# A change to a kernel

A Trainium2 kernel in raw Bass. Each change is traced through the code before it is run; then its result is given, and at the end why.

## The inputs

From the reference program:

~~~python
kernel_name = 'mk_flamingo_gated_d2_seqx_r4_9b6004'
~~~

The reference program's inputs, by name, type and shape:

~~~text
x: float32 [8, 256, 512]
ctx_2048: float32 [8, 256, 512]
g_xattn: float32 [2]
g_ffn: float32 [2]
L0_xattn_q_w: float32 [512, 512]
L0_xattn_q_b: float32 [512]
L0_xattn_k_w: float32 [512, 512]
L0_xattn_k_b: float32 [512]
L0_xattn_v_w: float32 [512, 512]
L0_xattn_v_b: float32 [512]
L0_xattn_k_img_w: float32 [512, 512]
L0_xattn_k_img_b: float32 [512]
L0_xattn_v_img_w: float32 [512, 512]
L0_xattn_v_img_b: float32 [512]
L0_xattn_o_w: float32 [512, 512]
L0_xattn_o_b: float32 [512]
L0_xattn_norm_q_w: float32 [512]
L0_xattn_norm_k_w: float32 [512]
L0_xattn_norm_k_img_w: float32 [512]
L0_ffn_w_gate: float32 [2048, 512]
L0_ffn_w_up: float32 [2048, 512]
L0_ffn_w_down: float32 [512, 2048]
L0_ffn_ln_weight: float32 [2048]
L1_xattn_Wq: float32 [512, 2048]
L1_xattn_Wk: float32 [512, 2048]
L1_xattn_Wv: float32 [512, 2048]
L1_xattn_Wo: float32 [2048, 512]
L1_ffn_ln1_w: float32 [512]
L1_ffn_ln2_w: float32 [512]
L1_ffn_kv_d_w: float32 [512, 128]
L1_ffn_q_d_w: float32 [512, 128]
L1_ffn_k_u_w: float32 [128, 256]
L1_ffn_v_u_w: float32 [128, 512]
L1_ffn_q_u_w: float32 [128, 256]
L1_ffn_rope_k_w: float32 [512, 256]
L1_ffn_rope_q_w: float32 [128, 256]
L1_ffn_o_w: float32 [512, 512]
L1_ffn_sh_gate: float32 [512, 256]
L1_ffn_sh_up: float32 [512, 256]
L1_ffn_sh_down: float32 [256, 512]
L1_ffn_r_gate: float32 [7, 512, 256]
L1_ffn_r_up: float32 [7, 512, 256]
L1_ffn_r_down: float32 [7, 256, 512]
L1_ffn_router_w: float32 [512, 7]
L1_ffn_router_b: float32 [7]
~~~

## The kernel

This version passes the check below. Parts that the changes do not touch are left out, as marked.

~~~python
from contextlib import ExitStack
import numpy as np
import concourse.bass as bass
from concourse import mybir
ALU = mybir.AluOpType
ACT = mybir.ActivationFunctionType
AX = mybir.AxisListType
F32 = mybir.dt.float32
F32R = mybir.dt.float32r
BF16 = mybir.dt.bfloat16
F16 = mybir.dt.float16
I32 = mybir.dt.int32
U32 = mybir.dt.uint32
P = 128
BATCH, SEQ, D = 8, 256, 512
TOK = BATCH * SEQ
TILES = TOK // P
TB = SEQ // P
C = D // P
NH = 16
# ... lines 21 to 36 left out
class Chain:
    def __init__(self, eng, sem, begun):
        self.eng, self.sem, self.begun, self.base, self.n = eng, sem, begun, 0, 0
    def turn(self, base):
        self.base, self.n = base, 0
# ... lines 42 to 44 left out
    def wait(self):
        self.eng.wait_ge(self.sem, self.base + self.n)
# ... lines 47 to 56 left out
class Picks:
    def __init__(self, nc, ctx):
        def sb(name, shape, dt=F32):
            return ctx.enter_context(nc.sbuf_tensor(f"picks_{name}", shape, dt, side="right"))
        self.pick, self.share, self.spread = sb("pick", [P, C, P], F32R), sb("share", [P, 2, D // NH]), sb("spread", [P, 2, P])
PER_WEIGHT = 8
class Handed:
    def __init__(self, nc, ctx, w_dram, banks):
        self.base = nc.sbuf_base
# ... lines 66 to 68 left out
        self.s_ps = banks
        self.w_dram = w_dram
        self.wq_dram = nc.dram_tensor("wq_scratch", (3, P, PER_WEIGHT * 1024), BF16, kind="Internal").ap()
class FirstTiles:
# ... lines 73 to 82 left out
        def sem(name):
            return nc.alloc_semaphore(f"b_{name}")
# ... lines 85 to 89 left out
        def place(name, shape, dt=F32):
# ... lines 91 to 106 left out
        self.base = base
# ... lines 108 to 174 left out
    def silu(self, act, n, k):
# ... lines 176 to 181 left out
        act.activation(self.sg[:, k % 2, :], self.g_ps[:, k % 2, :], ACT.Silu,
                       scale=self.gate_scale[:, n // 2 % 2, n % 2:n % 2 + 1]).then_inc(self.sg_done, 1)
# ... lines 184 to 187 left out
class Attention:
    def __init__(self, nc, ctx, tag, ident, units, s_ps):
        self.ident, self.units = ident[:, :], units
        def sb(name, shape, dt=F32):
            return ctx.enter_context(nc.sbuf_tensor(f"{tag}_{name}", shape, dt))
        self.prob = sb("prob", [P, 2, 4, SEQ])
        self.prob_hi, self.prob_lo = (sb(n, [P, TB, 4, SEQ], F32R) for n in ("prob_hi", "prob_lo"))
        self.neg_peak, self.mass, self.inv_mass = (sb(n, [P, 2, 4]) for n in ("neg_peak", "mass", "inv_mass"))
        self.s_ps = s_ps
        self.t_ps = ctx.enter_context(nc.psum_tensor(f"{tag}_t_ps", [P, TB, 512], F32))
        self.o_ps = ctx.enter_context(nc.psum_tensor(f"{tag}_o_ps", [P, 2, 512], F32))
        def sem(name):
            return nc.alloc_semaphore(f"{tag}_{name}")
        self.s_ready, self.peak_found, self.peak_done, self.exp_done = sem("s_ready"), sem("peak_found"), sem("peak_done"), sem("exp_done")
# ... lines 202 to 204 left out
    def scores(self, pe, b, u, q_of, k_of):
        n = b * self.units + u
        for j in range(4):
# ... lines 208 to 210 left out
            if j % 2 == 1:
                mm.then_inc(self.s_ready, 1)
    def find_peak(self, dve, b, u):
        n = b * self.units + u
        for half in range(2):
            js = slice(2 * half, 2 * half + 2)
            dve.wait_ge(self.s_ready, 2 * n + (half + 1))
            dve.tensor_reduce(self.neg_peak[:, u % 2, js], self.s_ps[:, js, :], AX.X, ALU.max, negate=True).then_inc(self.peak_done, 1)
    def exponentials(self, act, b, u):
        n = b * self.units + u
        act.wait_ge(self.t_ready, at(b, TB * self.units, TB * (u - 1)))
        for j in range(4):
            if j % 2 == 0:
                act.wait_ge(self.peak_done, 2 * n + (j // 2 + 1))
# ... lines 225 to 276 left out
def image_attention(nc, x_res, ident, begun, x_dram, ctx_t, w_t, rows, gate, handed, picks, early, early_gate, early_ln):
    tag = "a"
    HD = D // NH
# ... lines 280 to 284 left out
    PIECE = 1024
# ... lines 286 to 289 left out
    with ExitStack() as ctx:
        def sb(name, shape, dt=F32):
            return ctx.enter_context(nc.sbuf_tensor(f"{tag}_{name}", shape, dt))
        def sem(name):
            return nc.alloc_semaphore(f"{tag}_{name}")
# ... lines 295 to 300 left out
        row = sb("row", [P, 6, D])
# ... lines 302 to 316 left out
        neg_peak = sb("neg_peak", [P, TB, P])
        peak_t = sb("peak_t", [P, SEQ], F32R)
# ... lines 319 to 326 left out
        s_ps = handed.s_ps
# ... lines 328 to 338 left out
        blanked, picked, pick_done, spread_done = sem("blanked"), sem("picked"), sem("pick_done"), sem("spread_done")
# ... lines 340 to 343 left out
        s_ready, peak_done, st_ready, exp_done = sem("s_ready"), sem("peak_done"), sem("st_ready"), sem("exp_done")
# ... lines 345 to 380 left out
        def bank_of(name, s):
            return ring[:, use_of[name, s] % BANKS, :]
        def free_of(name, s):
            return ring_free[use_of[name, s] % BANKS]
        def await_ready(eng, name, s):
            eng.wait_ge(ring_ready, use_of[name, s] + 1)
        def await_free(eng, name, s):
            eng.wait_ge(free_of(name, s), use_of[name, s] // BANKS + 1)
        @block.sync
        def _(sp):
# ... lines 391 to 409 left out
            def load_piece(k):
# ... lines 411 to 416 left out
                cols = slice(n % PER_WEIGHT * PIECE, (n % PER_WEIGHT + 1) * PIECE)
                sp.dma_start(piece(k), handed.w_dram[n // PER_WEIGHT][:, cols]).then_inc(piece_in[r], 16)
            def store_piece(k):
                n = k - PIECES
                cols = slice(n % PER_WEIGHT * PIECE, (n % PER_WEIGHT + 1) * PIECE)
                sp.wait_ge(rounded, n + 1)
                sp.dma_start(handed.wq_dram[n // PER_WEIGHT][:, cols], piece(k).bitcast(BF16)[:, 0:PIECE]).then_inc(piece_out[buffer_of[k]], 16)
# ... lines 424 to 455 left out
        def _(pool):
# ... lines 457 to 473 left out
            pool.memset(neg_peak[:, :, :], 0.0).then_inc(blanked, 1)
            pool.memset(pick_f, 0.0).then_inc(blanked, 1)
            pool.memset(spread_f[:, :, :], 0.0).then_inc(blanked, 1)
            pool.memset(share[:, :, :], 1.0).then_inc(blanked, 1)
            pool.wait_ge(blanked, 4)
            for j in range(4):
                if j > 0:
                    pool.wait_ge(picked, C * j)
                for c in range(C):
                    pool.affine_select(out=pick_f[:, c, :], in_=pick_f[:, c, :], compare_op=ALU.not_equal, fill=1.0,
                                       base=-(HD * j + c), pattern=[[0, P]], channel_multiplier=1).then_inc(picked, 1)
            for r in range(2):
                for j in range(4):
                    mine = slice(HD * j, HD * (j + 1))
                    pool.affine_select(out=spread_f[:, r, mine], in_=spread_f[:, r, mine], compare_op=ALU.not_equal, fill=1.0,
                                       base=-(HD * j + r), pattern=[[0, HD]], channel_multiplier=1)
# ... lines 490 to 514 left out
        def _(pe):
# ... lines 516 to 557 left out
            def turn_peaks(i):
# ... lines 559 to 562 left out
                pe.wait_ge(peak_done, C * i + C)
                use("mt", i, emit)
            def scores(s, c):
# ... lines 566 to 570 left out
                else:
                    pe.wait_ge(peak_done, C * s + c)
                for t in range(TB):
                    tok = slice(t * P, (t + 1) * P)
                    for n, (q, k) in enumerate(((qt_hi, kt_lo), (qt_hi, kt_hi), (qt_lo, kt_hi))):
                        for j in range(4):
                            mine = slice(HD * j, HD * (j + 1))
                            mm = pe.matmul(s_ps[:, j, t, :], q[mine, c, tok], k[mine, c, :], start=n == 0, stop=n == 2)
                mm.then_inc(s_ready, 1)
            def turned_scores(i, c):
                if c == 0:
                    pe.wait_ge(pick_done, 1)
                    await_free(pe, "mt", i)
                else:
                    pe.wait_ge(exp_done, 2 * (C * i + c))
                for t in range(TB):
                    tok = slice(t * P, (t + 1) * P)
                    for n, (k, q) in enumerate(((kt_lo, qt_hi), (kt_hi, qt_hi), (kt_hi, qt_lo))):
                        for j in range(4):
                            mine = slice(HD * j, HD * (j + 1))
                            pe.matmul(s_ps[:, j, t, :], k[mine, c, tok], q[mine, c, :], start=n == 0, stop=False)
                    for j in range(4):
                        mine = slice(HD * j, HD * (j + 1))
# ... lines 594 to 609 left out
            def masses(i, h, r):
# ... lines 611 to 617 left out
                if r == 0:
                    pe.wait_ge(ring_free[use_of[f"m{h}", i] % BANKS], use_of[f"m{h}", i] // BANKS)
                    emit(bank_of(f"m{h}", i)).then_inc(mass_half, 1)
# ... lines 621 to 638 left out
            pe.wait_ge(blanked, 4)
# ... lines 640 to 722 left out
        def _(act):
# ... lines 724 to 730 left out
            def peaks(i):
                await_ready(act, "mt", i)
                if i > 0:
                    act.wait_ge(st_ready, C * i)
                act.activation(peak_t[:, :], bank_of("mt", i)[:, 0:SEQ], ACT.Copy).then_inc(free_of("mt", i), 1)
            def x_high(s, t):
# ... lines 737 to 739 left out
                act.activation(xt_hi[:, :, t * P:(t + 1) * P], chunks(bank_of(f"xt{t}", s)), ACT.Copy).then_inc(xt_hi_done, 1)
            def keys_high(s, t):
                await_ready(act, f"kt{t}", s)
                act.activation(kt_hi[:, :, t * P:(t + 1) * P], chunks(bank_of(f"kt{t}", s)), ACT.Copy).then_inc(kt_hi_done, 1)
            def queries_high(s, t):
                await_ready(act, f"qt{t}", s)
                act.activation(qt_hi[:, :, t * P:(t + 1) * P], chunks(bank_of(f"qt{t}", s)), ACT.Copy).then_inc(qt_hi_done, 1)
# ... lines 747 to 759 left out
            def exponentials(i, c):
# ... lines 761 to 770 left out
                for half in range(2):
                    js = slice(2 * half, 2 * half + 2)
                    act.activation(prob[:, n % 2, js], s_ps[:, js], ACT.Exp).then_inc(exp_done, 1)
# ... lines 774 to 783 left out
            def next_weights(i, place):
                for k in steps_of(i, place):
# ... lines 786 to 791 left out
                    else:
# ... lines 793 to 796 left out
                        act.activation(of, of, ACT.Identity, bias=shifts[:, 0:1], scale=inv_mean[:, w:w + 1]).then_inc(shifted, 1)
# ... lines 798 to 874 left out
        def _(dve):
# ... lines 876 to 925 left out
            def biased(name, s, to, n):
                await_ready(dve, name, s)
                dve.tensor_tensor(to, bank_of(name, s), row[:, n, :], ALU.add).then_inc(free_of(name, s), 1)
# ... lines 929 to 934 left out
            def low(name, s, t, to, high, done):
                dve.wait_ge(done, TB * s + t + 1)
                cols = slice(t * P, (t + 1) * P)
                dve.tensor_tensor(to[:, :, cols], chunks(bank_of(f"{name}{t}", s)), f32(high[:, :, cols]),
                                  ALU.subtract).then_inc(free_of(f"{name}{t}", s), 1)
            def find_peak(s, c):
                dve.wait_ge(s_ready, C * s + c + 1)
                if s > 0:
                    await_ready(dve, "mt", s - 1)
                dve.tensor_reduce(neg_peak[:, :, c::HD].rearrange("p t j -> p j t"), s_ps[:, :, :, :], AX.X, ALU.max,
                                  negate=True).then_inc(peak_done, 1)
            def invert(i, h):
# ... lines 947 to 949 left out
                dve.reciprocal(inv_mass[:, :], bank_of(f"m{h}", i)[:, 0:SEQ]).then_inc(free_of(f"m{h}", i), 1)
            def divide(i, h):
                await_ready(dve, f"n{h}", i)
                dve.wait_ge(o_raw_done, 2 * i + h + 1)
                dve.tensor_tensor(o_f[:, :, :], o_f[:, :, :], bank_of(f"n{h}", i).rearrange("p (r q) -> p r q", r=2),
                                  ALU.mult).then_inc(free_of(f"n{h}", i), 1)
            def add_to_x(i, t):
# ... lines 957 to 959 left out
                dve.scalar_tensor_tensor(x, bank_of(f"o{t}", i), gain[:, 0:1], x, ALU.mult, ALU.add).then_inc(free_of(f"o{t}", i), 1)
# ... lines 961 to 964 left out
            def first_tiles():
                dve.tensor_copy(early.ident_h[:, :], ident[:, :]).then_inc(early.ident_done, 1)
# ... lines 967 to 972 left out
            def mean_magnitudes():
                await_ready(dve, "mean", 0)
                dve.tensor_reduce(total[:, :], bank_of("mean", 0)[:, 0:PIECES].rearrange("p (w k) -> p w k", w=3), AX.X,
                                  ALU.add).then_inc(free_of("mean", 0), 1)
# ... lines 977 to 1065 left out
def quantised_ffn(nc, x_res, ident, begun, handed, early, cross, cross_w, ctx_t):
# ... lines 1067 to 1070 left out
    with ExitStack() as ctx:
        def sb(name, shape, dt=F32):
            return ctx.enter_context(nc.sbuf_tensor(f"b_{name}", shape, dt))
        def sem(name):
            return nc.alloc_semaphore(f"b_{name}")
# ... lines 1076 to 1111 left out
        def _(pool):
            def weight(n, k):
# ... lines 1114 to 1116 left out
                cols = quarter(k)
                pool.tensor_tensor(hw[:, n % 2, cols], h[n % 2][:, cols], lnw[:, cols], ALU.mult).then_inc(hw_done, 1)
# ... lines 1119 to 1177 left out
        def _(act):
# ... lines 1179 to 1183 left out
            def round_h(n):
# ... lines 1185 to 1187 left out
                act.activation(hq[:, :], hw[:, n % 2, :], ACT.Copy, scale=h_scale[:, n % 2:n % 2 + 1], bias=ROUND + HALF_BITS).then_inc(hq_done, 1)
# ... lines 1189 to 1316 left out
class CrossHanded:
    def __init__(self, nc, ctx, base_of_w, banks):
        def sb(name, shape, dt=F32):
            return ctx.enter_context(nc.sbuf_tensor(f"bc_{name}", shape, dt, side="right"))
        def sem(name):
            return nc.alloc_semaphore(f"c_{name}")
# ... lines 1323 to 1326 left out
        self.both = at_offset("ctx", [P, 2, C, SEQ], F32R, self.base_of_context)
# ... lines 1328 to 1331 left out
        self.s_ps = banks[:, 2:4, :, :].rearrange("p b t s -> p (b t) s")
# ... lines 1333 to 1339 left out
        base = self.base = nc.sbuf_top
# ... lines 1341 to 1410 left out
    def heads(self, pe, n, w, hi, lo, k):
        def emit(bank):
            for h in range(2):
                cols = slice((2 * k + h) * P, (2 * k + h + 1) * P)
# ... lines 1415 to 1427 left out
    def inputs_low(self, dve, s, t, of, free):
        tok = slice(t * P, (t + 1) * P)
        dve.wait_ge(self.xt_hi_done, TB * s + t + 1)
        dve.tensor_tensor(self.xt_lo[:, :, tok], chunks(of), f32(self.xt_hi[:, :, tok]), ALU.subtract).then_inc(free, 1)
# ... lines 1432 to 1436 left out
def cross_attention(nc, x_res, ident, begun, handed, kept, ctx_t, w_t, gate, latent_w, latent_ln):
    HD = 2048 // NH
# ... lines 1439 to 1445 left out
    with ExitStack() as ctx:
        def sb(name, shape, dt=F32):
            return ctx.enter_context(nc.sbuf_tensor(f"c_{name}", shape, dt))
        def sem(name):
            return nc.alloc_semaphore(f"c_{name}")
# ... lines 1451 to 1460 left out
        both, ctx_hi, ctx_lo, ctx_f = handed.both, handed.ctx_hi, handed.ctx_lo, handed.ctx_f
# ... lines 1462 to 1503 left out
        def bank_of(name, s):
            return ring[:, use_of[name, s] % 2, :]
        def free_of(name, s):
            return ring_free[use_of[name, s] % 2]
        def await_ready(eng, name, s):
            eng.wait_ge(ring_ready, use_of[name, s] + 1)
        def await_free(eng, name, s):
            eng.wait_ge(free_of(name, s), use_of[name, s] // 2 + 1)
# ... lines 1512 to 1594 left out
        def _(pe):
# ... lines 1596 to 1629 left out
            def turn_x(s, t):
                pe.wait_ge(xn_done, s)
                handed.turn_x(pe, use_of[f"xt{t}", s], t, ident)
# ... lines 1633 to 1638 left out
            def weigh(s):
                await_free(pe, "f4", s)
                await_free(pe, "f5", s)
                att.weigh(pe, s, lambda j, t: (v_hi[:, t, j * HD:(j + 1) * HD], v_lo[:, t, j * HD:(j + 1) * HD]),
# ... lines 1643 to 1648 left out
            def turn_rows(t):
                pe.wait_ge(scaled, 1)
                def emit(bank):
                    for c in range(C):
                        mm = pe.transpose(bank[:, c * P:(c + 1) * P], rows[:, t, c * P:(c + 1) * P], ident[:, :])
# ... lines 1654 to 1702 left out
        def _(act):
# ... lines 1704 to 1710 left out
            def inputs_high(s, t):
# ... lines 1712 to 1715 left out
                handed.inputs_high(act, s, t, bank_of(f"xt{t}", s))
            def front_high(s, k):
                await_ready(act, f"f{k}", s)
                act.activation(front(k)[0], bank_of(f"f{k}", s), ACT.Copy, scale=SCALE if k < 2 else 1.0).then_inc(front_hi_done, 1)
# ... lines 1720 to 1723 left out
            def first_rows():
                act.wait_ge(scales_done, 1)
                act.wait_ge(latent_lo_done, 2)
                for t in range(TB):
                    act.activation(rows[:, t, :], x_res[:, t, :], ACT.Identity, bias=handed.shift[:, t:t + 1],
                                   scale=handed.row_rstd[:, 0, t:t + 1]).then_inc(rows_done, 1)
            def turned_high():
                for t in range(TB):
                    await_ready(act, f"d{t}", LAST)
                    act.activation(xt_hi[:, :, t * P:(t + 1) * P], chunks(bank_of(f"d{t}", LAST)), ACT.Copy).then_inc(turned_hi_done, 1)
# ... lines 1734 to 1737 left out
            for s in TURNS:
# ... lines 1739 to 1769 left out
                if s == LAST:
                    await_ready(act, "dl", LAST)
                    act.activation(handed.lat_hi[:, :, :].rearrange("p n q -> p (n q)"), bank_of("dl", LAST), ACT.Copy).then_inc(lat_hi_done, 1)
# ... lines 1773 to 1787 left out
        def _(dve):
            def front_low(s, k):
                dve.wait_ge(front_hi_done, 6 * s + k + 1)
                high, low = front(k)
                if k < 2:
                    ins = dve.scalar_tensor_tensor(low, bank_of(f"f{k}", s), SCALE, f32(high), ALU.mult, ALU.subtract)
                else:
                    ins = dve.tensor_tensor(low, bank_of(f"f{k}", s), f32(high), ALU.subtract)
                ins.then_inc(free_of(f"f{k}", s), 1)
# ... lines 1797 to 1806 left out
            def turned_low():
                for t in range(TB):
                    cols = slice(t * P, (t + 1) * P)
                    dve.wait_ge(turned_hi_done, t + 1)
                    dve.tensor_tensor(xt_lo[:, :, cols], chunks(bank_of(f"d{t}", LAST)), f32(xt_hi[:, :, cols]),
                                      ALU.subtract).then_inc(free_of(f"d{t}", LAST), 1)
            def add_to_x(s):
                if s == 0:
                    dve.wait_ge(gain_done, 1)
                for t in range(TB):
                    x = x_res[:, s % BATCH * TB + t, :]
                    await_ready(dve, f"o{t}", s)
                    dve.scalar_tensor_tensor(x, bank_of(f"o{t}", s), gain[:, 0:1], x, ALU.mult, ALU.add).then_inc(free_of(f"o{t}", s), 1)
            chain = Chain(dve, chain_steps, begun)
            for s in TURNS:
# ... lines 1822 to 1852 left out
                if turned(s + 2):
                    handed.inputs_low(dve, s + 2, 0, bank_of("xt0", s + 2), free_of("xt0", s + 2))
# ... lines 1855 to 1857 left out
                if s == LAST:
# ... lines 1859 to 1861 left out
                    dve.tensor_tensor(handed.lat_lo[:, :, :].rearrange("p n q -> p (n q)"), bank_of("dl", LAST),
                                      f32(handed.lat_hi[:, :, :]).rearrange("p n q -> p (n q)"), ALU.subtract).then_inc(free_of("dl", LAST), 1)
                if now:
                    att.output_low(dve, s, o_lo[:, :, :], o_hi[:, :, :], att.o_ps[:, :, :].rearrange("p k (j q) -> p (k j) q", j=2))
                if turned(s + 2):
                    handed.inputs_low(dve, s + 2, 1, bank_of("xt1", s + 2), free_of("xt1", s + 2))
# ... lines 1868 to 1884 left out
class ExpertHanded:
    def __init__(self, nc, ctx, late_base, expert_words):
        def sb(name, shape, dt=F32):
            return ctx.enter_context(nc.sbuf_tensor(f"el_{name}", shape, dt))
# ... lines 1889 to 1892 left out
        base = nc.sbuf_base + 4 * TB * D
        self.w_hi = nc.alloc_sbuf_tensor_at("el_w_hi", [P, expert_words], F32R, offset=base)
        self.raw = nc.alloc_sbuf_tensor_at("el_raw", [P, expert_words], F32, offset=base + 4 * expert_words)
# ... lines 1896 to 1908 left out
def latent_attention(nc, x_res, h_res, h_sq, ident, begun, handed, picks, w_dram, rope_dram, late, expert_dram, expert_rows):
    HD = D // NH
    RD = HD // 2
    HALF = NH * RD
    SCALE = float(HD) ** -0.5
# ... lines 1914 to 1921 left out
    with ExitStack() as ctx:
        def sb(name, shape, dt=F32):
            return ctx.enter_context(nc.sbuf_tensor(f"d_{name}", shape, dt))
        def sem(name):
            return nc.alloc_semaphore(f"d_{name}")
        v = sb("v", [P, 2, TB, D])
        a = sb("a", [P, TB, D])
        raw = sb("raw", [P, PART])
        at_f = sb("at_f", [P, C, SEQ])
        kf, qf = sb("kf", [P, TB, NH, HD]), sb("qf", [P, TB, NH, HD])
        first_out = [sb(n, [P, PART], F32R) for n in ("first_out_hi", "first_out_lo")]
# ... lines 1933 to 1939 stand in the diff
        rot = sb("rot", [P, 2, NH, RD])
        qt_hi, qt_lo = sb("qt_hi", [P, C, SEQ], F32R), sb("qt_lo", [P, C, SEQ], F32R)
        kt_hi, kt_lo = sb("kt_hi", [P, C, SEQ], F32R), sb("kt_lo", [P, C, SEQ], F32R)
# ... lines 1943 to 1949 stand in the diff
        ring = ctx.enter_context(nc.psum_tensor("d_ring", [P, BANKS, 512], F32))
        query_places = handed.late_hi, handed.late_lo
        parts = {"rope_k": [w[:, 0:PART] for w in query_places]}
        halves = [[w[:, :].rearrange("p (c n) -> p c n", c=C // 2) for w in first_out],
# ... lines 1954 to 1956 left out
            for name, n in names:
                parts[name] = [w[k][:, at_col:at_col + n] for w in (handed.latent_hi, handed.latent_lo)]
                at_col += n
        for name in ("kv_d", "q_d", "rope_k"):
# ... lines 1961 to 1967 stand in the diff
        products, first_products, q_rotated, k_rotated = sem("products"), sem("first_products"), sem("q_rotated"), sem("k_rotated")
        kt_hi_done, qt_hi_done = sem("kt_hi_done"), sem("qt_hi_done")
        s_ready, peak_done, st_ready, exp_done, cut_done, w_ready = (
            sem(n) for n in ("s_ready", "peak_done", "st_ready", "exp_done", "cut_done", "w_ready"))
# ... lines 1972 to 1974 left out
        UP = 2 * (late.raw.shape[1] // 3)
# ... lines 1976 to 1979 left out
        PLACES = (("lq", 1), ("lk", 1), ("mt", 0), ("q0", 1), ("q1", 1), ("k0", 1), ("k1", 1), ("m0", 0), ("v0", 1),
# ... lines 1981 to 1987 left out
        def bank_of(name, s):
            return ring[:, use_of[name, s] % BANKS, :]
        def free_of(name, s):
            return ring_free[use_of[name, s] % BANKS]
        def await_ready(eng, name, s):
            eng.wait_ge(ring_ready, use_of[name, s] + 1)
        def await_free(eng, name, s):
            eng.wait_ge(free_of(name, s), use_of[name, s] // BANKS + 1)
# ... lines 1996 to 2014 left out
        def _(pool):
# ... lines 2016 to 2042 left out
            def cut(i, c):
                n = C * i + c
                pool.wait_ge(exp_done, 2 * n + 2)
                for t in range(TB):
                    block = prob[:, n % PROBS, :, t * SEQ:t * SEQ + P]
                    ins = pool.affine_select(out=block, in_=block, compare_op=ALU.is_ge, fill=0.0, base=0,
                                             pattern=[[0, 4], [1, P]], channel_multiplier=-1)
                ins.then_inc(cut_done, 1)
            def output_low(i, h):
# ... lines 2052 to 2061 stand in the diff
                now, nxt = here(i), here(i + 1)
                if nxt:
                    rotate("q", i + 1, 0, qf, q_rotated)
                if now:
                    cut(i, 0)
# ... lines 2067 to 2087 left out
        def _(pe):
# ... lines 2089 to 2093 left out
            def turn(name, s, of):
                bank = claim(name, s)
                for c in range(C):
                    mm = pe.transpose(bank[:, c * P:(c + 1) * P], of[:, c * P:(c + 1) * P], ident[:, :])
# ... lines 2098 to 2111 left out
            def from_latents(n, t, w, bank):
                tok = slice(t * P, (t + 1) * P)
                return split_product(pe, bank, (lat_hi[:, n, tok], lat_lo[:, n, tok]), w, True, True)
# ... lines 2115 to 2131 left out
                turn(f"qt{t}", s, heads(qf, t))
            def turn_keys(s, t):
                pe.wait_ge(k_rotated, TB * s + t + 1)
                turn(f"kt{t}", s, heads(kf, t))
            def turn_peaks(i):
# ... lines 2137 to 2143 stand in the diff
                    if s > 0:
                        pe.wait_ge(exp_done, 2 * C * s)
                    for name in ("kt0", "kt1", "qt0", "qt1"):
                        await_free(pe, name, s)
                else:
                    pe.wait_ge(peak_done, C * s + c)
                for t in range(TB):
                    tok = slice(t * P, (t + 1) * P)
                    cols = slice(t * P, t * P + SEQ)
# ... lines 2153 to 2163 stand in the diff
                    await_free(pe, "mt", i)
                else:
                    pe.wait_ge(exp_done, 2 * (C * i + c))
                for t in range(TB - 1, -1, -1):
                    tok = slice(t * P, (t + 1) * P)
                    cols = slice(t * P, t * P + SEQ)
                    for n, (k, q) in enumerate(((kt_lo, qt_hi), (kt_hi, qt_hi), (kt_hi, qt_lo))):
                        for j in range(4):
                            mine = slice(HD * j, HD * (j + 1))
                            pe.matmul(s_ps[:, j, cols], k[mine, c, tok], q[mine, c, :], start=n == 0, stop=False)
                    for j in range(4):
                        mine = slice(HD * j, HD * (j + 1))
                        mm = pe.matmul(s_ps[:, j, cols], pick[mine, c, :], peak_t[mine, :], start=False, stop=True)
                mm.then_inc(st_ready, 1)
            def weigh(i, c):
# ... lines 2179 to 2185 left out
                for t in range(TB):
                    for j in range(4):
                        head = slice((4 * c + j) * HD, (4 * c + j + 1) * HD)
                        mm = pe.matmul(o_ps[HD * j:HD * (j + 1), c % 2, t * P:], v[:, (i + 1) % 2, t, head],
                                       prob[:, n % PROBS, j, t * SEQ:SEQ + t * P], start=t == 0, stop=t == TB - 1)
                mm.then_inc(w_ready, 1)
            def masses(i, h):
                bank = claim(f"m{h}", i)
                for r in range(2):
                    n = C * i + 2 * h + r
                    for t in range(TB):
                        for j in range(4):
                            mm = pe.matmul(bank[HD * j:HD * (j + 1), t * P:SEQ], share[:, r, :], prob[:, n % PROBS, j, t * SEQ:SEQ + t * P],
# ... lines 2199 to 2206 left out
            def outputs(i, t, half):
                bank = claim(f"o{t}", i) if half == 0 else bank_of(f"o{t}", i)
# ... lines 2209 to 2215 left out
            pe.wait_ge(blanked, 2)
            for i in TURNS:
# ... lines 2218 to 2252 left out
                if now:
                    weigh(i, 3)
                    masses(i, 1)
                if after and now:
# ... lines 2257 to 2264 stand in the diff
                    turn_inputs(1, 1)
                if now:
                    inverses(i, 1)
                    if i == 0:
# ... lines 2269 to 2287 left out
        def _(act):
# ... lines 2289 to 2291 left out
            def normalise(s):
                if s * TB >= FIRST:
                    act.wait_ge(scales_done, 1)
                for t in range(TB):
                    n = s * TB + t
                    act.activation(h_res[:, n, :], x_res[:, n, :], ACT.Identity, bias=shift[:, n:n + 1],
                                   scale=handed.row_rstd[:, 0, n:n + 1]).then_inc(y_done, 1)
            def inputs(s, t):
# ... lines 2300 to 2302 left out
                act.activation(at_f[:, :, t * P:(t + 1) * P], chunks(bank_of(f"xt{t}", s)), ACT.Copy).then_inc(free_of(f"xt{t}", s), 1)
# ... lines 2304 to 2308 left out
            def latent_high(name, s):
                await_ready(act, name, s)
                await_ready(act, "q1" if name == "lq" else "v1", s - 1)
                act.activation(lat_hi[:, name == "lq", :], bank_of(name, s)[:, 0:SEQ], ACT.Copy).then_inc(lat_hi_done, 1)
            def peaks(i):
# ... lines 2314 to 2320 stand in the diff
                    await_ready(act, f"{name}t{t}", s - 1)
                act.activation(of[:, t].rearrange("p h (k d) -> p k h d", k=2),
                               bank_of(f"{name}{t}", s).rearrange("p (k h d) -> p k h d", k=2, h=NH), ACT.Copy
                               ).then_inc(free_of(f"{name}{t}", s), 1)
            def value(s, t):
# ... lines 2326 to 2328 left out
                act.activation(v[:, (s + 1) % 2, t, :], bank_of(f"v{t}", s), ACT.Copy).then_inc(free_of(f"v{t}", s), 1)
            def turned_high(name, s, t, to, done):
                await_ready(act, f"{name}{t}", s)
                act.activation(to[:, :, t * P:(t + 1) * P], chunks(bank_of(f"{name}{t}", s)), ACT.Copy).then_inc(done, 1)
            def exponentials(i, c):
# ... lines 2334 to 2339 left out
                for half in range(2):
                    js = slice(2 * half, 2 * half + 2)
                    act.activation(prob[:, n % PROBS, js], s_ps[:, js, 0:CAUSAL], ACT.Exp, scale=SCALE).then_inc(exp_done, 1)
# ... lines 2343 to 2358 left out
            def shared_high(k):
                cols = slice(k * UP, UP if k == 0 else None)
# ... lines 2361 to 2363 left out
                act.activation(late.w_hi[:, cols], late.raw[:, cols], ACT.Copy).then_inc(shared_hi_done[k], 1)
# ... lines 2365 to 2428 left out
        def _(dve):
# ... lines 2430 to 2439 left out
            def latent_low(name, s):
                dve.wait_ge(lat_hi_done, 2 * s - (1 if name == "lq" else 0))
                n = name == "lq"
                dve.tensor_tensor(lat_lo[:, n, :], bank_of(name, s)[:, 0:SEQ], f32(lat_hi[:, n, :]), ALU.subtract).then_inc(free_of(name, s), 1)
            def low(name, s, t, to, high, done):
                dve.wait_ge(done, TB * s + t + 1)
                cols = slice(t * P, (t + 1) * P)
# ... lines 2447 to 2457 stand in the diff
                    await_ready(dve, f"n{1 - h}", i - 1 + h)
                dve.reciprocal(inv_mass[:, :], bank_of(f"m{h}", i)[:, 0:SEQ]).then_inc(free_of(f"m{h}", i), 1)
            def divide(i, h):
                await_ready(dve, f"n{h}", i)
                dve.wait_ge(o_raw_done, 2 * i + h + 1)
                dve.tensor_tensor(o_f[:, :, :], o_f[:, :, :], bank_of(f"n{h}", i).rearrange("p (r q) -> p r q", r=2),
                                  ALU.mult).then_inc(free_of(f"n{h}", i), 1)
            def add_to_y(i, t):
                await_ready(dve, f"o{t}", i)
                y = h_res[:, i * TB + t, :]
                dve.tensor_tensor(y, bank_of(f"o{t}", i), y, ALU.add).then_inc(free_of(f"o{t}", i), 1)
# ... lines 2469 to 2480 left out
                dve.tensor_tensor(part[:, 1, :, RD // 2:], x[:, :, 0:RD // 2], sin[:, :, RD // 2:], ALU.mult).then_inc(first_products, 1)
                dve.wait_ge(first_products, t + 1)
                dve.tensor_tensor(x, part[:, 0], part[:, 1], ALU.add).then_inc(k_rotated, 1)
            def shared_low():
# ... lines 2485 to 2492 stand in the diff
            for i in TURNS:
                now, nxt, after = here(i), here(i + 1), here(i + 2)
                if nxt and now:
                    latent_low("lq", i + 1)
# ... lines 2497 to 2544 left out
def expert_ffn(nc, x_res, h_res, h_sq, ident, begun, early, w_dram, out, rows_dram):
    ROUTED = w_dram.shape[0] - 1
    I = w_dram.shape[2] // (3 * C)
    IC = I // P
    W = w_dram.shape[2]
    UP = 2 * C * I
    SLOTS = 8
# ... lines 2552 to 2562 left out
    with ExitStack() as ctx:
        def sb(name, shape, dt=F32):
            return ctx.enter_context(nc.sbuf_tensor(f"e_{name}", shape, dt))
        def at_top(name, shape, dt=F32):
            return ctx.enter_context(nc.sbuf_tensor(f"e_{name}", shape, dt, side="right"))
        def sem(name):
            return nc.alloc_semaphore(f"e_{name}")
        prob, first, second, mask, tot, run_a = (at_top(n, [P, TILES, SLOTS]) for n in ("prob", "first", "second", "mask", "tot", "run_a"))
# ... lines 2571 to 2603 left out
        before, ones, row_no = (raw[:, 1, k * P:(k + 1) * P] for k in range(2, 5))
# ... lines 2605 to 2617 left out
        mask_done, placed, expert_done, halves_done, col_hot, col_valued, valued_done, met_ready, slots_done, shares_valued = (
            sem(n) for n in ("mask_done", "placed", "expert_done", "halves_done", "col_hot", "col_valued", "valued_done", "met_ready",
# ... lines 2620 to 2676 left out
        def _(pool):
# ... lines 2678 to 2680 left out
            pool.affine_select(out=before[:, :], in_=ones[:, :], compare_op=ALU.is_gt, fill=0.0, base=0,
# ... lines 2682 to 2684 left out
            pool.iota(unit_no[:, :], [[1, MOST]], base=0, channel_multiplier=0, allow_small_or_imprecise_dtypes=True)
            pool.iota(row_no[:, :], [[1, P]], base=0, channel_multiplier=0, allow_small_or_imprecise_dtypes=True)
            pool.iota(col_no[:, :], [[1, COLS]], base=0, channel_multiplier=0, allow_small_or_imprecise_dtypes=True)
            pool.iota(pair_no[:, :], [[1, PT]], base=0, channel_multiplier=0, allow_small_or_imprecise_dtypes=True)
            pool.iota(lane[:, :], [[0, 1]], base=1, channel_multiplier=1, allow_small_or_imprecise_dtypes=True)
            pool.iota(blank_row[:, :], [[0, MOST], [P, TB]], base=TOK + 1, channel_multiplier=1,
# ... lines 2691 to 2728 left out
        def _(pe):
            def turn(b):
# ... lines 2731 to 2733 left out
                for t in range(TB):
                    for c in range(C):
                        mm = pe.transpose((t_ps, d_ps)[b % 2][:, t, c * P:(c + 1) * P], r[:, b % 2, t, c * P:(c + 1) * P], ident[:, :])
# ... lines 2737 to 2745 left out
            def turn_back(b):
# ... lines 2747 to 2749 left out
                for t in range(TB):
                    mm = pe.transpose(u_ps[:, b % 2, t * P:(t + 1) * P], prob_t[:, b % 2, t * P:(t + 1) * P], ident[:, :])
                mm.then_inc(pt_ready, 1)
            def find_places():
                pe.wait_ge(mask_done, 1)
                pe.wait_ge(before_done, 1)
                pe.wait_ge(rt_done, TB * BATCH)
                picked = mask[:, :, :].rearrange("p n e -> p (n e)")
# ... lines 2758 to 2768 left out
            def turn_rows(n):
# ... lines 2770 to 2775 left out
                for t in range(TB):
                    for c in range(C):
                        mm = pe.transpose(t_ps[:, t, c * P:(c + 1) * P], gathered(j)[:, t, c * P:(c + 1) * P], ident[:, :])
                mm.then_inc(xt_ready, 1)
            def up(n):
# ... lines 2781 to 2790 left out
                for ps, side, ready in ((g_ps, w[0], g_ready), (u_ps, w[1], u_ready)):
                    for k in range(IC):
                        for c in range(C):
                            cols = slice(k * P, (k + 1) * P)
                            mm = split_product(pe, ps[:, n % 2, k * SEQ:(k + 1) * SEQ], (side[0][:, c, cols], side[1][:, c, cols]),
                                               (hi[:, c, :], lo[:, c, :]), c == 0, c == C - 1)
                    mm.then_inc(ready, 1)
            def down(n):
# ... lines 2799 to 2808 left out
                for t in range(TB):
                    for k in range(IC):
                        tok = slice(t * P, (t + 1) * P)
                        mm = split_product(pe, d_ps[:, t, :], (act_hi[:, n % 2, k, tok], act_lo[:, n % 2, k, tok]),
# ... lines 2813 to 2842 left out
        def _(act):
# ... lines 2844 to 2883 left out
            def take_second(n):
# ... lines 2885 to 2891 left out
                act.activation(r[:, j % 2, 1, :], d_ps[:, 1, :], ACT.Copy, scale=slot_share[:, TB * j + 1:TB * j + 2]).then_inc(d_copied, 1)
# ... lines 2893 to 2903 left out
            for n in range(UNITS):
                middle(n)
                high(n)
                if n == 1:
                    act.wait_ge(col_hot, 1)
                    act.activation(valued[:, :, 1, :], in_col, ACT.Copy, scale=lane[:, 0:1]).then_inc(valued_done, 1)
# ... lines 2910 to 2922 left out
        def _(dve):
# ... lines 2924 to 2944 left out
            def choose():
                dve.wait_ge(prob_in, BATCH)
                dve.wait_ge(numbered, 1)
                for value, hot_one in ((best, first), (next_best, second)):
                    step(dve.tensor_reduce(value[:, :], prob[:, :, :], AX.X, ALU.max))
# ... lines 2950 to 2955 left out
                dve.tensor_tensor(mask[:, :, :], first[:, :, :], second[:, :, :], ALU.add).then_inc(mask_done, 1)
# ... lines 2957 to 3119 left out
def decoder(nc, a, out):
    with ExitStack() as ctx:
        x_res = ctx.enter_context(nc.sbuf_tensor("x_res", [P, TILES, D], F32))
        ident = ctx.enter_context(nc.sbuf_tensor("ident", [P, P], F32))
        begun = ctx.enter_context(nc.semaphore("begun"))
        blank = ctx.enter_context(nc.semaphore("blank"))
        with nc.Block() as block:
            @block.gpsimd
            def _(pool):
                pool.memset(ident[:, :], 0.0).then_inc(blank, 1)
# ... lines 3130 to 3204 left out
~~~

## The check

Each version is built for the chip and then run in the instruction-level simulator with its race detector on. The run must end, and the outputs must be finite and agree with the reference within bounds. A version can fail by a data race, a semaphore race, a deadlock, NaN or inf, wrong values, a read of memory that it has not written, or a refusal by the build. The simulator fills memory that was never written with NaN and refuses most reads of bytes that still belong to an earlier tile.

## Change 1, to the kernel above

~~~diff
--- before.py
+++ after.py
@@ -1933,7 +1933,7 @@
         prob = sb("prob", [P, PROBS, 4, CAUSAL])
         ln, shift, ratio = handed.ln, handed.shift, handed.ratio
         rope = sb("rope_sb", [P, 2, TB, RD])
-        mask_f, mask, ident_b = sb("mask_f", [P, P]), sb("mask", [P, P], BF16), sb("ident_b", [P, P], BF16)
+        mask = sb("mask", [P, SEQ])
         junk = sb("junk", [P, D], BF16)
         at_hi, at_lo = handed.xt_hi, handed.xt_lo
         lat_hi, lat_lo = handed.lat_hi, handed.lat_lo
@@ -1943,7 +1943,7 @@
         o_hi, o_lo = sb("o_hi", [P, C, SEQ], F32R), sb("o_lo", [P, C, SEQ], F32R)
         o_f, inv_mass = sb("o_f", [P, 2, SEQ]), sb("inv_mass", [P, SEQ])
         pick, share, spread_f = picks.pick, picks.share, picks.spread
-        neg_peak = sb("neg_peak", [P, TB, P])
+        peak = sb("peak", [P, TB, P])
         peak_t = sb("peak_t", [P, SEQ], F32R)
         s_ps = ctx.enter_context(nc.psum_tensor("d_s_ps", [P, 4, 512], F32))
         o_ps = ctx.enter_context(nc.psum_tensor("d_o_ps", [P, 2, SEQ], F32))
@@ -1961,7 +1961,7 @@
             parts[name] = [w.rearrange("p (c n) -> p c n", c=C) for w in parts[name]]
         rope_in = sem("rope_in")
         w_in, w_hi_done, w_lo_done = ([sem(f"{n}{k}") for k in range(2)] for n in ("w_in", "w_hi_done", "w_lo_done"))
-        blanked, masked, mask_done = (sem(n) for n in ("blanked", "masked", "mask_done"))
+        blanked, masked = sem("blanked"), sem("masked")
         stats_done, steps, scales_done, y_done, a_done = (sem(n) for n in ("stats_done", "steps", "scales_done", "y_done", "a_done"))
         ring_ready, ring_free = sem("ring_ready"), [sem(f"ring_free{n}") for n in range(BANKS)]
         at_f_done, at_hi_done, at_lo_done, lat_hi_done = (sem(n) for n in ("at_f_done", "at_hi_done", "at_lo_done", "lat_hi_done"))
@@ -2052,10 +2052,10 @@
                 pool.wait_ge(o_hi_done, 2 * i + h + 1)
                 pool.tensor_tensor(o_lo[:, 2 * h:2 * h + 2, :], o_f[:, :, :], f32(o_hi[:, 2 * h:2 * h + 2, :]),
                                    ALU.subtract).then_inc(o_lo_done, 1)
-            pool.memset(mask_f[:, :], 0.0).then_inc(blanked, 1)
-            pool.memset(neg_peak[:, :, :], 0.0).then_inc(blanked, 1)
+            pool.memset(mask[:, :], 0.0).then_inc(blanked, 1)
+            pool.memset(peak[:, :, :], 0.0).then_inc(blanked, 1)
             pool.wait_ge(blanked, 2)
-            pool.affine_select(out=mask_f[:, :], in_=mask_f[:, :], compare_op=ALU.is_ge, fill=-1e30, base=0,
+            pool.affine_select(out=mask[:, P:], in_=mask[:, P:], compare_op=ALU.is_ge, fill=-1e30, base=0,
                                pattern=[[-1, P]], channel_multiplier=1).then_inc(masked, 1)
             pool.wait_ge(rope_in, 16)
             for i in TURNS:
@@ -2137,7 +2137,7 @@
                 pe.wait_ge(peak_done, C * i + C)
                 bank = claim("mt", i)
                 for t in range(TB):
-                    mm = pe.transpose(bank[:, t * P:(t + 1) * P], neg_peak[:, t, :], ident[:, :])
+                    mm = pe.transpose(bank[:, t * P:(t + 1) * P], peak[:, t, :], ident[:, :])
                 mm.then_inc(ring_ready, 1)
             def scores(s, c):
                 if c == 0:
@@ -2153,11 +2153,7 @@
                     for n, (q, k) in enumerate(((qt_hi, kt_lo), (qt_hi, kt_hi), (qt_lo, kt_hi))):
                         for j in range(4):
                             mine = slice(HD * j, HD * (j + 1))
-                            pe.matmul(s_ps[:, j, cols], q[mine, c, tok], k[mine, c, :], start=n == 0, stop=n == 2)
-                for t in range(TB):
-                    for j in range(4):
-                        mm = pe.matmul(s_ps[:, j, 2 * t * P:(2 * t + 1) * P], ident_b[:, :], mask[:, :], start=False, stop=True,
-                                       skip_group_check=True)
+                            mm = pe.matmul(s_ps[:, j, cols], q[mine, c, tok], k[mine, c, :], start=n == 0, stop=n == 2)
                 mm.then_inc(s_ready, 1)
             def turned_scores(i, c):
                 if c == 0:
@@ -2257,8 +2253,6 @@
                     turn_inputs(i + 2, 0)
                     turn_inputs(i + 2, 1)
                 if nxt:
-                    if i == -1:
-                        pe.wait_ge(mask_done, 1)
                     scores(i + 1, 0)
                 if i == -1:
                     turn_inputs(1, 0)
@@ -2314,7 +2308,7 @@
                 await_ready(act, "mt", i)
                 if i > 0:
                     act.wait_ge(st_ready, C * i)
-                act.activation(peak_t[:, :], bank_of("mt", i)[:, 0:SEQ], ACT.Copy).then_inc(free_of("mt", i), 1)
+                act.activation(peak_t[:, :], bank_of("mt", i)[:, 0:SEQ], ACT.Copy, scale=-1.0).then_inc(free_of("mt", i), 1)
             def plain(name, s, t, of):
                 await_ready(act, f"{name}{t}", s)
                 if s > 0:
@@ -2447,11 +2441,15 @@
                 dve.tensor_tensor(to[:, :, cols], chunks(bank_of(f"{name}{t}", s)), f32(high[:, :, cols]),
                                   ALU.subtract).then_inc(free_of(f"{name}{t}", s), 1)
             def find_peak(s, c):
-                dve.wait_ge(s_ready, C * s + c + 1)
                 if s > 0:
                     await_ready(dve, "mt", s - 1)
-                dve.tensor_reduce(neg_peak[:, 0, c::HD], s_ps[:, :, 0:P], AX.X, ALU.max, negate=True)
-                dve.tensor_reduce(neg_peak[:, 1, c::HD], s_ps[:, :, P:P + SEQ], AX.X, ALU.max, negate=True).then_inc(peak_done, 1)
+                dve.wait_ge(s_ready, C * s + c + 1)
+                for t in range(TB):
+                    cols = slice(t * P, P + t * SEQ)
+                    for j in range(4):
+                        ins = dve.tensor_tensor_reduce(s_ps[:, j, cols], s_ps[:, j, cols], mask[:, P - t * P:], 1.0, -3e38, ALU.add,
+                                                       ALU.max, peak[:, t, c + j * HD:c + j * HD + 1])
+                ins.then_inc(peak_done, 1)
             def invert(i, h):
                 await_ready(dve, f"m{h}", i)
                 if 2 * i + h > 0:
@@ -2485,8 +2483,6 @@
                 dve.wait_ge(shared_hi_done[0], 1)
                 dve.tensor_tensor(late.w_lo[:, 0:UP], late.raw[:, 0:UP], f32(late.w_hi[:, 0:UP]), ALU.subtract)
             dve.wait_ge(masked, 1)
-            dve.tensor_copy(mask[:, :], mask_f[:, :])
-            dve.tensor_copy(ident_b[:, :], ident[:, :]).then_inc(mask_done, 1)
             dve.wait_ge(rope_in, 16)
             rotate_first(0)
             rotate_first(1)
~~~

### Trace

1. Hunks in order.
- Tiles: `mask_f` [P,P], bf16 `mask` and `ident_b` go; one fp32 `mask` [P, SEQ] = [128, 256] comes.
- `neg_peak` is renamed `peak`, same shape [128, 2, 128].
- Semaphore `mask_done` is removed.
- Pool: memsets `mask` and `peak`; `affine_select` acts on `mask[:, P:]`.
- PE `turn_peaks`: transposes `peak`.
- PE `scores`: the mask matmuls go; `s_ready` hangs on the last score matmul.
- PE loop: the wait on `mask_done` goes.
- ACT `peaks`: the Copy gains `scale=-1.0`.
- DVE `find_peak`: two waits swap; two reduces become eight `tensor_tensor_reduce`, in place on `s_ps`, accumulator into `peak`.
- DVE prologue: two copies go, with the `mask_done` increment.

2. Space. Bytes per partition before: 512 + 256 + 256 = 1024. After: 256 × 4 = 1024. No growth.

3. Writers of `mask`. The memset covers all 256 columns, `pool.wait_ge(blanked, 2)` precedes the select, and the select increments `masked`. `dve.wait_ge(masked, 1)` stays in the prologue, ahead of the `TURNS` loop, so every DVE read of `mask` follows both writes. With `pattern=[[-1, P]], channel_multiplier=1`, column 128+i keeps 0 where p − i ≥ 0 and takes −1e30 elsewhere. Columns 0..127 stay 0. The `peak` memset is covered by the same chain, blanked then masked, so DVE's first write of `peak` follows it. PE keeps `pe.wait_ge(blanked, 2)` for the columns of `peak` that DVE never writes.

4. Shapes in `find_peak`. t=0: cols 0:128, `mask[:, 128:]`, width 128, the triangle. t=1: cols = slice(128, 128+256) = 128:384, `mask[:, 0:]`, width 256: zeros over keys 0..127, triangle over keys 128..255. In `scores`, t=0 writes columns 0:256, then t=1 writes 128:384 with `start=n == 0`. Final layout: 0:128 is tile 0 against keys 0..127, 128:384 is tile 1 against all keys. The old matmuls masked columns 0:128 and 256:384; the new triangle lands on those same columns. Widths and places agree.

5. Accumulator columns. HD = 32; `c + j * HD` gives 0, 32, 64, 96 for c=0, 2, 34, 66, 98 for c=2 and 3, 35, 67, 99 for c=3, which are the columns of the old `c::HD`. The sign moves to ACT: `peak_t` = −1 × transposed `peak`, the value it held before. Every row keeps its diagonal, so the maximum is a finite score and not −3e38 or −1e30. Values match.

6. Operand legality. One tensor input is PSUM, the other SBUF; the Trainium skill, "PSUM — Partial Sum Buffer", allows a VectorE instruction at most one tensor input from PSUM and requires PSUM writes of a 4-byte dtype. `s_ps` is F32, so both hold. Output and input are the identical pattern. The Trainium skill does not say what the argument order of `tensor_tensor_reduce` is; the order out, in0, in1, scale, seed, op0, op1, accumulator is read from the call itself. A Copy with an immediate scale already stands in `front_high`, and fp32 in, F32R out is unchanged.

7. Removed waits. `mask_done` ordered PE's reads of `ident_b` and `mask`; both reads are gone with it. Did it carry anything else to `scores(0, 0)`? It implied DVE's prologue up to the copies, which read `ident` and `mask_f` only. The operands of `scores` are covered by `await_free(pe, name, s)` on kt0, kt1, qt0, qt1, incremented by DVE's `low`, itself behind `kt_hi_done` and `qt_hi_done`. Those waits remain, so the operands are ordered without it.

8. Counts. `s_ready`: one increment per `scores` call, still; waits `C*s + c + 1` are 1 for (0,0), 14 for (3,1), 32 for (7,3). The tensor engine page, "TensorE: Matmul & The Clock Gate" in the Trainium skill, states that matmuls start and end in program order, so the increment on the last matmul covers the 24. `peak_done`: one per `find_peak`; `turn_peaks(i)` waits 4, …, 32; `scores(s, c)` waits `C*s + c`: 1, 2, 3 for s=0, 31 for (7,3). Both waits in `find_peak` still precede the work, so swapping them creates no cycle.

9. New hazard: DVE now writes `s_ps`, where it only read. Predecessors: ACT's `exponentials` of sequence s−1 read `s_ps`; `scores(s, 0)` waits `exp_done >= 2*C*s` (8 for s=1, 56 for s=7), and DVE waits `s_ready` behind it. Successors: `scores(s, c)` for c>0 waits `peak_done >= C*s + c`. `turned_scores(i, 0)` has `await_free(pe, "mt", i)`, reached through ACT's `peaks`, `ring_ready` from `turn_peaks(i)`, and `peak_done >= C*i + C`. So each PE overwrite follows the `peak_done` of the last `find_peak` on those banks. The masked scores left in PSUM are read by no one: the next groups begin with `start=True` and overwrite.

10. Does one increment on the eighth instruction cover the seven before it? The old code also incremented only on its second reduce, but those read PSUM and these write it. The PSUM page of step 6 gives VectorE's queue as strict FIFO. The Trainium skill, "VectorE: DVE Perf Modes", says the next DVE op does not start until the pipe has emptied, warns that this is no fence for a same-engine read of what was just written, and counts an accumulator output as a second instruction. The warning needs testing on the neighbours: the eight instructions touch `s_ps[:, j, 0:128]` and `s_ps[:, j, 128:384]` for j = 0..3, all disjoint, and eight distinct `peak` columns. None reads another's output. Across calls, `find_peak(s, c+1)` reads `s_ps` only after `peak_done`, PE's rewrite and `s_ready`. The seven earlier writes have left the pipe before the eighth starts, and the consumer is released at the eighth's completion.

11. Write-after-read on `peak`. `find_peak(s, ·)` for s>0 has `await_ready(dve, "mt", s - 1)`, met by the transposes of `turn_peaks(s-1)` completing. Its place ahead of the `s_ready` wait still puts it before the first write.

12. Bank conflicts. `s_ps[:, j]` is one bank per j. During `find_peak`, PE is held off those banks by step 9's waits, and ACT's next read follows `turned_scores`. The waits at the head of `exponentials` are left out, and the diff does not touch them.

13. Leftover names. No printed line of `latent_attention` still uses `mask_f`, `ident_b`, `neg_peak` or `mask_done`; `neg_peak` in `image_attention` and `mask_done` in `expert_ffn` are separate locals.

14. Weighing. Shapes, values, counts and space all close, and no fault is certain on any schedule. The riskiest new access is DVE's in-place write of `s_ps` against PE's next matmuls, closed by `pe.wait_ge(peak_done, C * s + c)` and by `await_free(pe, "mt", i)`. The remaining doubts, in order: the builder's rules for `tensor_tensor_reduce` with a PSUM output, then the single increment behind eight accumulator writes. The printed lines show neither failing, so the version is expected to pass.

Verdict before the run: it passes the check (chance of passing: 70 in 100).

### Result

The version passed the check. It also gave the right result on a Trainium2 chip.

## Why change 1 passed

A near version failed with a data race:

~~~text
PsumBankConflict: PSUM bank conflict (core 0): DVE READ(d_s_ps) and the earlier PE WRITE(d_s_ps) both use PSUM bank 0, partitions 0-31, and nothing orders them: the earlier instruction is PE instruction #11229 and engine DVE is only synchronized with PE instructions through #11220.
Prior Instruction I-20656 :  PE Matmult out=[dt.float32@d_s_ps_set+128:[[2048, 128], [1, 256]]] in=[dt.float32r@d_kt_hi_set:[[1024, 32], [1, 256]], dt.float32r@d_qt_lo_set+128:[[1024, 32], [1, 128]]] start_tensor_calc=False stop_tensor_calc=True tile_size=(32, 128) tile_position=(0, 0) 
[cut]
~~~

From that version to this one:

~~~diff
--- before.py
+++ after.py
@@ -2155,5 +2155,5 @@
                             mine = slice(HD * j, HD * (j + 1))
                             mm = pe.matmul(s_ps[:, j, cols], q[mine, c, tok], k[mine, c, :], start=n == 0, stop=n == 2)
-                    mm.then_inc(s_ready, 1)
+                mm.then_inc(s_ready, 1)
             def turned_scores(i, c):
                 if c == 0:
@@ -2444,6 +2444,6 @@
                 if s > 0:
                     await_ready(dve, "mt", s - 1)
-                for t in range(TB):
-                    dve.wait_ge(s_ready, TB * (C * s + c) + t + 1)
+                dve.wait_ge(s_ready, C * s + c + 1)
+                for t in range(TB):
                     cols = slice(t * P, P + t * SEQ)
                     for j in range(4):
~~~

The risk lies in `s_ps`, where both token tiles of head j share one bank: t=0 writes columns 0:256 and t=1 writes 128:384 of `s_ps[:, j]`. PE and DVE must be kept apart by bank, not by column. The rule is stated on the PSUM page of step 6: two engines on one bank and quadrant collide even at different addresses. The message applies the same rule.

Two lines keep it right: `mm.then_inc(s_ready, 1)` stands after the `t` loop, on the last of 24 matmuls, and `dve.wait_ge(s_ready, C * s + c + 1)` stands ahead of all eight reduces. Before the change the increment likewise followed every write, on the last mask matmul.

The near version incremented once per `t` and waited `TB * (C * s + c) + t + 1`, so DVE's t=0 read started while PE still wrote t=1. The message names I-20656, a matmul into `d_s_ps_set+128`, 256 wide, from `d_kt_hi_set` and `d_qt_lo_set+128` at tile position (0, 0): t=1, third pair, j=0, bank 0. It is PE #11229, nine past #11220, matching the ninth t=1 matmul. The DVE read is likely t=0, j=0, columns 0:128, bytes that matmul does not write. On a chip that page predicts `PSUM_COLLISION` and wrong reads; not run.

The trace in hindsight. The forecast was right. Step 8 decided it: one `s_ready` increment covering all 24 matmuls, waited before any reduce. Step 12 closed the banks by pointing to step 9's waits, but never stated that both tiles share a bank, the point the near version broke. Steps 4 and 5 are false for tile 0 of the old code. By the PSUM page, t=1's `start=n == 0` matmul clears the written-bits of the whole bank, so the old `start=False` mask matmul overwrote columns 0:128 instead of adding to them. The old peak of tile 0 was therefore the mask's maximum, 0, and `peak_t` does not hold the value it held before. The peak only shifts the scores ahead of a normalised exponential, which fits both versions passing. Step 10 overstates the VectorE page, which also says that an op that is not held starts earlier, so the seven writes are not shown to have left the pipe before the eighth starts. Step 5's values also rested on a guessed argument order (step 6); step 7's use of DVE's `low` on kt and qt, and step 12's `exponentials` waits, rested on left-out lines. The pass and the chip result settle the builder's acceptance of a PSUM output for `tensor_tensor_reduce`; the single `peak_done` increment behind eight accumulator writes raised no race and gave right values in these runs.

To carry over. When a change moves the increment that releases a PSUM reader, or splits the reader per tile, check whether the tiles share a bank and quadrant; if so, the increment must follow the last matmul that PE issues into that bank before it waits for the reader, even where the columns are disjoint.
